# A change to a kernel

A Trainium2 kernel in raw Bass. Each change is traced through the code before it is run; then its result is given, and at the end why.

## The inputs

The reference program's inputs, by name, type and shape:

~~~text
x: float32 [8, 256, 512]
ctx_2048: float32 [8, 256, 512]
mask_1x1xSxS2_fc1: float32 [1, 1, 256, 256]
mask_Bx1xSxS2_ff1: float32 [8, 1, 256, 256]
L0_xattn_Wq: float32 [256, 256]
L0_xattn_Wk: float32 [256, 256]
L0_xattn_Wv: float32 [256, 256]
L0_xattn_Wo: float32 [256, 256]
L0_xattn_ln_q_g: float32 [256]
L0_xattn_ln_q_b: float32 [256]
L0_xattn_ln_kv_g: float32 [256]
L0_xattn_ln_kv_b: float32 [256]
L0_xattn_ffn_ln_g: float32 [256]
L0_xattn_ffn_ln_b: float32 [256]
L0_xattn_W1: float32 [256, 512]
L0_xattn_b1: float32 [512]
L0_xattn_W2: float32 [512, 256]
L0_xattn_b2: float32 [256]
L1_xattn_ln1_s: float32 [512]
L1_xattn_ln1_b: float32 [512]
L1_xattn_w_qkv: float32 [512, 1536]
L1_xattn_b_qkv: float32 [1536]
L1_xattn_w_ao: float32 [512, 512]
L1_xattn_b_ao: float32 [512]
L1_xattn_ln2_s: float32 [512]
L1_xattn_ln2_b: float32 [512]
L1_xattn_w_q: float32 [512, 512]
L1_xattn_b_q: float32 [512]
L1_xattn_w_kv: float32 [512, 1024]
L1_xattn_b_kv: float32 [1024]
L1_xattn_w_co: float32 [512, 512]
L1_xattn_b_co: float32 [512]
L1_xattn_ln3_s: float32 [512]
L1_xattn_ln3_b: float32 [512]
L1_xattn_w1: float32 [512, 2048]
L1_xattn_b1: float32 [2048]
L1_xattn_w2: float32 [2048, 512]
L1_xattn_b2: float32 [512]
~~~

## The kernel

This version passes the check below. Parts that the changes do not touch are left out, as marked.

~~~python
from contextlib import ExitStack
import concourse.bass as bass
from concourse import mybir
F32 = mybir.dt.float32
F32R = mybir.dt.float32r
BF16 = mybir.dt.bfloat16
ALU = mybir.AluOpType
ACT = mybir.ActivationFunctionType
AX_X = mybir.AxisListType.X
P = 128
BANK = 512
EPS = 1e-5
HEADS = 16
class Signal:
    def __init__(self, ctx, nc, name, per, unit=1):
        self.sem = ctx.enter_context(nc.semaphore(name))
        self.per = per
        self.unit = unit
    def at(self, b, n):
        return b * (self.per * self.unit) + n * self.unit
class Banks:
    def __init__(self, ctx, nc, name, n, read, **order):
        self.n = n
        self.tile = ctx.enter_context(nc.psum_tensor(name, [P, n, BANK], F32))
        self.read = read
        self.order = order
    def bank(self, section, use):
        return self.tile[:, self.order[section].index(use) % self.n, :]
    def claim(self, eng, section, use, b, late=False):
        at = self.order[section].index(use)
        if late and section == "steady":
            b = b + 1
        if at >= self.n:
            signal, n, is_late = self.read[self.order[section][at - self.n]]
            batch = b - 1 if is_late and section == "steady" else b
            eng.wait_ge(signal.sem, signal.at(batch, n))
        elif section != "first":
            k = at % self.n
            batch = b - 1 if section == "steady" else b
            if section == "steady":
                for i, u in list(enumerate(self.order["first"]))[::-1]:
                    if i % self.n == k:
                        signal, n, _ = self.read[u]
                        eng.wait_ge(signal.sem, signal.at(0, n))
                        break
            signal, n, is_late = [self.read[u] for i, u in enumerate(self.order["steady"]) if i % self.n == k][-1]
            eng.wait_ge(signal.sem, signal.at(batch, 0 if is_late else n))
        return self.bank(section, use)
def rowwise(v, tiles):
    return v.rearrange("(t p) -> p t", t=tiles)
def first_layer(nc, sems, x, ctx_in, pos, ident_in, W, hid, scratch_q, scratch_k, scratch_m):
    B, C, T = x.shape
    CT = C // P
    TT = T // P
    DH = C // HEADS
    F = W["W1"].shape[1]
    FT = F // P
    SCALE = float(DH) ** -0.5
    GROUP = P // 32
    NG = HEADS // GROUP
    RING = GROUP + 1
    Q_PARTS = (0, 0, 1, 1, 0, 2)
    K_PARTS = (0, 1, 0, 1, 2, 0)
    ROWS = len(Q_PARTS) * DH
    ROWS_M = ROWS + 3
    with ExitStack() as ctx:
        def sb(name, shape, dt=F32):
            return ctx.enter_context(nc.sbuf_tensor("a_" + name, shape, dt))
        def sig(name, per, unit=1):
            return Signal(sems, nc, "a_" + name, per, unit)
# ... lines 71 to 77 left out
        ident = sb("ident", [P, P])
# ... lines 79 to 107 left out
        def filled(name, per):
# ... lines 109 to 128 left out
        v_filled = sig("v_filled", 2)
# ... lines 130 to 154 left out
        front = [("tok", s, u) for s in range(2) for u in range(2)]
# ... lines 156 to 161 left out
        late = tail1 + tail2 + tail3
        read = {("m",): (m_rest, 1)}
# ... lines 164 to 172 left out
        read = {u: (*r, u in late) for u, r in read.items()}
        banks = Banks(ctx, nc, "a_d", 3, read, first=front + front2 + attn,
                      steady=front + tail1 + front2 + tail2 + tail3 + attn, last=late)
        score = ctx.enter_context(nc.psum_tensor("a_score", [P, 2, 2, BANK], F32))
        ctxp = ctx.enter_context(nc.psum_tensor("a_ctxp", [P, BANK], F32))
# ... lines 178 to 180 left out
        def _(sp):
            def load(dst, src, columns=False):
                sp.dma_start(dst, src, allow_slow_non_contiguous=columns).then_inc(weights_in.sem, 16)
            for s, src in enumerate((x, ctx_in)):
                sp.dma_start(xin[s][:], src[0].rearrange("(c p) t -> p c t", p=P)).then_inc(x_in[s].sem, 16)
# ... lines 186 to 194 left out
            def steps(b, fetch):
                if fetch:
                    for s, src in enumerate((x, ctx_in)):
                        sp.wait_ge(tok_filled[s].sem, tok_filled[s].at(b, 2))
                        sp.dma_start(xin[s][:], src[b + 1].rearrange("(c p) t -> p c t", p=P)).then_inc(x_in[s].sem, 16)
# ... lines 200 to 204 left out
                for s, (st, scr, order) in enumerate(((qst, scratch_q, Q_PARTS), (kst, scratch_k, K_PARTS))):
                    sp.wait_ge(parts_out[s].sem, parts_out[s].at(b, 3))
                    for c, part in enumerate(order):
                        sp.dma_start(st[c * DH:(c + 1) * DH, :, :],
                                     scr[b, part].rearrange("(h d) n -> d h n", d=DH)).then_inc(stacked.sem, 16)
# ... lines 210 to 229 left out
        def _(pool):
# ... lines 231 to 247 left out
            def front(b):
# ... lines 249 to 258 left out
        def _(pe_):
# ... lines 260 to 279 left out
            def front_b(sec, b):
                turn_to_channels(sec, b, 0, tokn[0])
                turn_to_channels(sec, b, 1, tokn[1])
                for s, (name, w, src) in enumerate((("q", wq, qnT), ("k", wk, kvnT))):
                    pe_.wait_ge(chan_done[s].sem, chan_done[s].at(b, CT))
                    for m in range(CT):
                        bank = banks.claim(pe_, sec, (name, m), b)
                        for k in range(CT):
                            mm = nc.tensor.matmul(bank, w[:, k, m * P:(m + 1) * P], src[:, k, :],
                                                  start=(k == 0), stop=(k == CT - 1))
                        mm.then_inc(qk_filled.sem, 1)
                for u in range(2):
                    bank = banks.claim(pe_, sec, ("v", u), b)
                    for t in range(2):
                        at = (2 * u + t) * P
                        for k in range(CT):
                            mm = nc.tensor.matmul(bank[:, t * C:(t + 1) * C], kvnT[:, k, at:at + P], wv[:, k, :],
                                                  start=(k == 0), stop=(k == CT - 1))
                    mm.then_inc(v_filled.sem, 1)
            def row_maxima(b, h):
                if h == 0:
                    pe_.wait_ge(stacked.sem, stacked.at(b, 2 * len(Q_PARTS)))
                for p in range(2):
# ... lines 303 to 306 left out
                    for j in range(2):
                        q = (2 * p + j) * P
                        mm = nc.tensor.matmul(score[:, p, j, :], qst[0:ROWS, h, q:q + P], kst[0:ROWS, h, :],
                                              start=True, stop=True)
                    mm.then_inc(score_filled.sem, 1)
# ... lines 312 to 317 left out
            def shifted_scores(b, h):
                if h == 0:
                    pe_.wait_ge(m_in.sem, m_in.at(b, 1))
                for p in range(2):
                    if h:
                        pe_.wait_ge(exp_done.sem, exp_done.at(b, 2 * h + p - 1))
                    for j in range(2):
                        k = (2 * p + j) * P
                        mm = nc.tensor.matmul(score[:, p, j, :], kst[0:ROWS_M, h, k:k + P], qst[0:ROWS_M, h, :],
                                              start=True, stop=True)
                    mm.then_inc(score_filled.sem, 1)
            def weigh_values(b, g):
# ... lines 330 to 333 left out
                for k in range(TT):
                    for j in range(GROUP):
                        h = GROUP * g + j
                        mm = nc.tensor.matmul(ctxp[32 * j:32 * j + 32, :], vaug[:, k, h, :], pt[:, h % RING, k, :],
                                              start=(k == 0), stop=(k == TT - 1), tile_position=(0, 32 * j))
                mm.then_inc(pv_done.sem, 1)
# ... lines 340 to 354 left out
            def tail_a(sec, b):
# ... lines 356 to 363 left out
                for m in range(CT):
                    bank = banks.claim(pe_, sec, ("y", m), b, late=True)
                    for k in range(CT):
                        mm = nc.tensor.matmul(bank, wo[:, k, m * P:(m + 1) * P], ctxT[:, k, :],
                                              start=(k == 0), stop=(k == CT - 1))
                    mm.then_inc(y_filled.sem, 1)
# ... lines 370 to 373 left out
            def tail_c(sec, b, m):
                if m < FT:
# ... lines 376 to 378 left out
                    for k in range(CT):
                        mm = nc.tensor.matmul(bank, w1[:, k, m * P:(m + 1) * P], hT[:, k, :],
                                              start=(k == 0), stop=(k == CT - 1))
                    mm.then_inc(f1_filled.sem, 1)
                else:
# ... lines 384 to 387 left out
                    for k in range(FT):
                        mm = nc.tensor.matmul(bank, w2[:, k, m * P:(m + 1) * P], gT[:, k, :],
                                              start=(k == 0), stop=(k == FT - 1))
                    mm.then_inc(f2_filled.sem, 1)
# ... lines 392 to 413 left out
        def _(act):
            def to_channels(sec, b, s, dst):
                for c in range(CT):
                    act.wait_ge(chan_filled[s].sem, chan_filled[s].at(b, c + 1))
                    nc.scalar.activation(dst[:, c, :], banks.bank(sec, ("chan", s, c)), ACT.Identity,
                                         bias=shifts[:, s, c:c + 1], scale=gains[:, s, c:c + 1]).then_inc(chan_done[s].sem, 1)
            def front_b(sec, b):
                act.wait_ge(r_done.sem, r_done.at(b, 0))
                to_channels(sec, b, 0, qnT)
                act.wait_ge(v_filled.sem, v_filled.at(b, 0))
# ... lines 424 to 433 left out
                for u in range(2):
                    act.wait_ge(v_filled.sem, v_filled.at(b, u + 1))
# ... lines 436 to 438 left out
            def attention(sec, b):
                act.wait_ge(m_filled.sem, m_filled.at(b, 1))
                act.wait_ge(m_out.sem, m_out.at(b, 0))
                nc.scalar.activation(mparts[:, 0, :], banks.bank(sec, ("m",))[0:HEADS, :], ACT.Copy,
                                     scale=-1.0).then_inc(m_high.sem, 1)
                for h in range(HEADS):
                    act.wait_ge(pv_done.sem, pv_done.at(b, 0 if h < RING else (h - RING) // GROUP + 1))
                    for p in range(2):
                        act.wait_ge(score_filled.sem, score_filled.at(b, 2 * HEADS + 2 * h + p + 1))
                        nc.scalar.activation(pt[:, h % RING, 2 * p:2 * p + 2, :], score[:, p, :, :], ACT.Exp,
                                             scale=SCALE).then_inc(exp_done.sem, 1)
# ... lines 450 to 457 left out
            def tail_c(sec, b):
                act.wait_ge(f2_filled.sem, f2_filled.at(b, 0))
                for m in range(FT):
                    act.wait_ge(f1_filled.sem, f1_filled.at(b, m + 1))
                    nc.scalar.activation(gT[:, m, :], banks.bank(sec, ("f1", m)), ACT.Gelu,
                                         bias=b1[:, m:m + 1]).then_inc(g_done.sem, 1)
# ... lines 464 to 477 left out
        def _(dve):
            def normalise(sec, b, s):
# ... lines 480 to 484 left out
                nc.vector.drain()
                for t in range(TT):
                    last = nc.vector.bn_aggr(mv[:, s, t, :], stats[:, s, t, :])
                nc.vector.drain()
# ... lines 489 to 517 left out
            def divide_context(sec, b, g):
                dve.wait_ge(ctx_filled.sem, ctx_filled.at(b, g + 1))
                bank = banks.bank(sec, ("ctx", g)).rearrange("p (t j c) -> p t j c", t=TT, c=32)
                nc.vector.reciprocal(rsum[:, g, :, :], bank[:, :, :, DH]).then_inc(ctx_sum.sem, 1)
# ... lines 522 to 561 left out
            nc.vector.memset(vaug[:, :, :, DH:DH + 1], 1.0).then_inc(consts.sem, 1)
# ... lines 563 to 582 left out
def attention_layer(nc, sems, hid, enc_in, masks, ident_in, W, mid_out, scratch):
    B, S, D = hid.shape
    KT = D // P
    TT = S // P
    DH = D // HEADS
    SCALE = float(DH) ** -0.5
# ... lines 589 to 592 left out
    ROWS = len(Q_PARTS) * DH
    HH = HEADS // 2
    G = 4
    NU = HEADS // G * TT
    SELF, CROSS = 0, 1
    def unit(u):
        half, rest = divmod(u, NU // 2)
        tile, four = divmod(rest, HH // G)
        return half, tile, four
    with ExitStack() as ctx:
        def sb(name, shape, dt=F32):
            return ctx.enter_context(nc.sbuf_tensor("b_" + name, shape, dt))
        def sig(name, per, unit=1):
            return Signal(sems, nc, "b_" + name, per, unit)
        wqkv = sb("wqkv", [P, KT, 3 * D])
        wkv = sb("wkv", [P, KT, 2 * D])
        wq2 = sb("wq2", [P, KT, D])
        wout = [sb(f"wout{a}", [P, KT, D]) for a in range(2)]
# ... lines 611 to 614 left out
        bkv = sb("bkv", [P, 2 * KT])
        bqs = sb("bqs", [P, 2, KT])
        bout = [sb(f"bout{a}", [P, D]) for a in range(2)]
        ident = sb("ident", [P, P])
        half = sb("half", [P, 1])
        mask = [sb(f"mask{a}", [P, TT, S]) for a in range(2)]
        minus = [sb(f"minus{a}", [P, TT, S]) for a in range(2)]
        xt = sb("xt", [P, TT, D])
        x1 = sb("x1", [P, TT, D])
        xn = sb("xn", [P, TT, D])
        enc = sb("enc", [P, TT, D])
        lnT = sb("lnT", [P, KT, S])
        encT = sb("encT", [P, KT, S])
# ... lines 628 to 631 left out
        full = sb("full", [P, KT, S])
        parts = sb("parts", [P, 2, KT, S], F32R)
        qst = sb("qst", [ROWS, 2, HH, S], F32R)
        kst = sb("kst", [ROWS, 2, HH, S], F32R)
        val = [sb(f"val{a}", [P, TT, D]) for a in range(2)]
        t = sb("t", [P, 2, G, S])
        nmax = sb("nmax", [P, NU, G])
        pr = sb("pr", [P, 2, G, S])
# ... lines 640 to 646 stand in the diff
        x_in = sig("x_in", 1, 16)
        enc_load = sig("enc_load", 1, 16)
        mask_in = sig("mask_in", 1, 16)
        set_up = sig("set_up", 1)
        minus_half = sig("minus_half", 1)
# ... lines 652 to 658 left out
        enc_filled = sig("enc_filled", 2)
        enc_done = sig("enc_done", 2)
        q_filled = [sig(f"q_filled{a}", 2) for a in range(2)]
        k_filled = [sig(f"k_filled{a}", 2) for a in range(2)]
        v_filled = [sig(f"v_filled{a}", TT) for a in range(2)]
        q_full = [sig(f"q_full{a}", KT) for a in range(2)]
        k_full = [sig(f"k_full{a}", KT) for a in range(2)]
        v_done = [sig(f"v_done{a}", TT) for a in range(2)]
        q_parts = [sig(f"q_parts{a}", 1) for a in range(2)]
        k_parts = [sig(f"k_parts{a}", 1) for a in range(2)]
        q_out = [sig(f"q_out{a}", 2, 16) for a in range(2)]
        k_out = [sig(f"k_out{a}", 2, 16) for a in range(2)]
        stacked = [[sig(f"stacked{a}{h}", 2 * len(Q_PARTS), 16) for h in range(2)] for a in range(2)]
        score_filled = [sig(f"score_filled{a}", NU) for a in range(2)]
        masked = [sig(f"masked{a}", NU) for a in range(2)]
        max_done = [sig(f"max_done{a}", NU) for a in range(2)]
        exp_done = [sig(f"exp_done{a}", NU) for a in range(2)]
        pt_filled = [sig(f"pt_filled{a}", NU * TT) for a in range(2)]
        pt_done = [sig(f"pt_done{a}", NU * TT) for a in range(2)]
        pv_done = [sig(f"pv_done{a}", NU) for a in range(2)]
        wide_done = [sig(f"wide_done{a}", NU) for a in range(2)]
        cx_done = [sig(f"cx_done{a}", NU) for a in range(2)]
        cxT_done = [sig(f"cxT_done{a}", KT) for a in range(2)]
        o_filled = [sig(f"o_filled{a}", TT) for a in range(2)]
# ... lines 683 to 703 stand in the diff
            read |= {("q", a, u): (q_full[a], 2 * u + 2) for u in range(2)}
            read |= {("k", a, u): (k_full[a], 2 * u + 2) for u in range(2)}
            read |= {("v", a, t_): (v_done[a], t_ + 1) for t_ in range(TT)}
            read |= {("pt", a, u, k): (pt_done[a], u * TT + k + 1) for u in range(NU) for k in range(TT)}
# ... lines 708 to 714 stand in the diff
        @block.sync
        def _(sp):
            def load(dst, src, columns=False):
                sp.dma_start(dst, src, allow_slow_non_contiguous=columns).then_inc(weights_in.sem, 16)
# ... lines 719 to 721 left out
            load(ident[:], ident_in)
# ... lines 723 to 727 left out
            load(bkv[:], rowwise(W["b_kv"], 2 * KT), True)
            for dst, n in ((wqkv, "w_qkv"), (wkv, "w_kv"), (wq2, "w_q"), (wout[0], "w_ao"), (wout[1], "w_co")):
                load(dst[:], W[n].rearrange("(k p) n -> p k n", p=P))
            for a, n in enumerate(("b_ao", "b_co")):
                load(bout[a][:], W[n].rearrange("(a n) -> a n", a=1).broadcast_to([P, D]))
            load(mask[0][:], tokens(masks[0][0, 0]))
            sp.dma_start(enc[:], tokens(enc_in[0])).then_inc(enc_load.sem, 16)
            sp.dma_start(mask[1][:], tokens(masks[1][0, 0])).then_inc(mask_in.sem, 16)
            def put(a, b, which):
                ready, out = (q_parts, q_out) if which == 0 else (k_parts, k_out)
# ... lines 738 to 741 left out
            def stack(a, b, h, kinds=(0, 1), first=False):
                if a == SELF:
                    if not first:
                        sp.wait_ge(score_filled[CROSS].sem, score_filled[CROSS].at(b - 1, (h + 1) * NU // 2))
                else:
                    sp.wait_ge(score_filled[SELF].sem, score_filled[SELF].at(b, (h + 1) * NU // 2))
                for which, (out, st, order) in enumerate(((q_out, qst, Q_PARTS), (k_out, kst, K_PARTS))):
# ... lines 749 to 751 left out
                    for c, part in enumerate(order):
                        sp.dma_start(st[c * DH:(c + 1) * DH, h, :, :].bitcast(F32),
                                     scratch[a][which][b, part, h * HH * DH:(h + 1) * HH * DH, :].rearrange(
                                         "(h d) n -> d h n", d=DH)).then_inc(stacked[a][h].sem, 16)
# ... lines 756 to 758 left out
            def late_steps(b, more):
# ... lines 760 to 763 left out
                if more:
                    sp.wait_ge(enc_filled.sem, enc_filled.at(b, 2))
                    sp.dma_start(enc[:], tokens(enc_in[b + 1])).then_inc(enc_load.sem, 16)
                stack(CROSS, b, 0, (1,))
                stack(CROSS, b, 1, (1,))
                put(CROSS, b, 0)
                stack(CROSS, b, 0, (0,))
                stack(CROSS, b, 1, (0,))
                if more:
                    front_puts(b + 1)
                    stack(SELF, b + 1, 0)
                    stack(SELF, b + 1, 1)
                    sp.wait_ge(max_done[CROSS].sem, max_done[CROSS].at(b, NU))
# ... lines 777 to 780 left out
            stack(SELF, 0, 0, first=True)
            stack(SELF, 0, 1, first=True)
# ... lines 783 to 787 left out
        def _(pool):
# ... lines 789 to 791 left out
            def rsqrt(b, a):
                pool.wait_ge(var_done[a].sem, var_done[a].at(b, 1))
                nc.gpsimd.tensor_tensor(rstd[:, a, :], vare[:, a, :], half[:].broadcast_to([P, TT]),
                                        ALU.pow).then_inc(rstd_done[a].sem, 1)
            def add_bias(b, a, x):
                pool.wait_ge(xn_done[a].sem, xn_done[a].at(b, 1))
                nc.gpsimd.tensor_tensor(x[:], x[:], bout[a][:].unsqueeze(1).broadcast_to([P, TT, D]),
# ... lines 799 to 803 left out
                add_bias(i, 1, x1)
                rsqrt(i + 1, 0)
                add_bias(i + 1, 0, xt)
            rsqrt(B - 1, 1)
# ... lines 808 to 815 stand in the diff
                            k = 2 * u + j
# ... lines 817 to 838 stand in the diff
            def front_project(sec, b):
# ... lines 840 to 852 stand in the diff
                if u % (NU // 2) == 0:
                    pe.wait_ge(stacked[a][h].sem, stacked[a][h].at(b, 2 * len(Q_PARTS)))
                if u >= 2:
                    pe.wait_ge(masked[a].sem, masked[a].at(b, u - 1))
                elif a == CROSS:
                    pe.wait_ge(masked[SELF].sem, masked[SELF].at(b, NU - 1 + u))
                elif not first:
                    pe.wait_ge(masked[CROSS].sem, masked[CROSS].at(b - 1, NU - 1 + u))
                for j in range(G):
                    hh = four * G + j
                    mm = nc.tensor.matmul(score[:, u % 2, j // 2, (j % 2) * S:(j % 2 + 1) * S],
# ... lines 864 to 870 stand in the diff
                        bank = banks.claim(pe, sec, ("pt", a, u, k), b, late=True)
                        for j in range(G):
                            last = nc.tensor.transpose(bank[:, j * P:(j + 1) * P], pr[:, u % 2, j, k * P:(k + 1) * P], ident[:])
                        last.then_inc(pt_filled[a].sem, 1)
                def weigh(u):
                    h, q, four = unit(u)
                    pe.wait_ge(pt_done[a].sem, pt_done[a].at(b, (u + 1) * TT))
                    if u == 0:
                        pe.wait_ge(v_done[a].sem, v_done[a].at(b, TT))
                    bank = banks.claim(pe, sec, ("w", a, u), b, late=True)
                    for k in range(TT):
                        for j in range(G):
                            head = (h * HH + four * G + j) * DH
                            nc.tensor.matmul(bank[j * DH:(j + 1) * DH, 0:P], val[a][:, k, head:head + DH],
                                             pt[:, u % 2, k, j * P:(j + 1) * P],
                                             start=(k == 0), stop=(k == TT - 1), tile_position=(0, j * DH))
                    pe.wait_ge(wide_done[a].sem, wide_done[a].at(b, u + 1))
                    mm = nc.tensor.transpose(bank[:, P:2 * P], wide[:, u % 2].rearrange("p a b -> p (a b)"), ident[:])
                    mm.then_inc(pv_done[a].sem, 1)
                for u in range(NU):
                    if u + 2 < NU:
                        scores(b, a, u + 2)
# ... lines 893 to 898 stand in the diff
                by_token(sec, b, ("o", a), wout[a], 0, cxT, o_filled[a], True)
            def second(sec, b):
                pe.wait_ge(xn_done[1].sem, xn_done[1].at(b, 1))
                turn(sec, b, ("turn", 1), xn, turn_filled[1])
                pe.wait_ge(ln_done[1].sem, ln_done[1].at(b, KT))
                project(sec, b, ("q", 1), wq2, 0, lnT, q_filled[1], True)
            pe.wait_ge(weights_in.sem, 16 * WEIGHTS)
            front_turn("first", 0)
            front_project("first", 0)
            front_values("first", 0)
# ... lines 909 to 915 stand in the diff
                if more:
                    front_turn(sec, b + 1)
                    front_project(sec, b + 1)
# ... lines 919 to 929 stand in the diff
            late_steps("last", B - 1, False)
        @block.scalar
        def _(act):
            def turned(sec, b, a):
                for k in range(KT):
                    act.wait_ge(turn_filled[a].sem, turn_filled[a].at(b, k // 2 + 1))
# ... lines 936 to 943 stand in the diff
                                         bias=bias[:, k:k + 1], scale=scale).then_inc(done[a].sem, 1)
            def front(sec, b, first):
                if not first:
                    act.wait_ge(q_filled[1].sem, q_filled[1].at(b - 1, 2))
                turned(sec, b, 0)
                if not first:
                    act.wait_ge(q_parts[1].sem, q_parts[1].at(b - 1, 1))
# ... lines 951 to 968 stand in the diff
                    act.wait_ge(pt_filled[a].sem, pt_filled[a].at(b, (u - 1) * TT))
                elif a == CROSS:
                    act.wait_ge(pt_filled[SELF].sem, pt_filled[SELF].at(b, (NU - 1 + u) * TT))
                elif not first:
                    act.wait_ge(pt_filled[CROSS].sem, pt_filled[CROSS].at(b - 1, (NU - 1 + u) * TT))
                for j in range(G):
# ... lines 975 to 981 stand in the diff
                        if k == 0:
                            if u >= 2:
                                act.wait_ge(pv_done[a].sem, pv_done[a].at(b, u - 1))
                        nc.scalar.activation(pt[:, u % 2, k, :], banks.bank(sec, ("pt", a, u, k)), ACT.Copy).then_inc(pt_done[a].sem, 1)
                exponentials(b, a, 1)
                for u in range(NU):
# ... lines 988 to 993 stand in the diff
                    act.wait_ge(cx_done[a].sem, cx_done[a].at(b, k // 2 * (NU // 2) + NU // 2 - 1 + k % 2))
                    nc.scalar.activation(cxT[:, k, :], cxT[:, k, :], ACT.Identity, bias=bias[:, k:k + 1]).then_inc(cxT_done[a].sem, 1)
            def second(sec, b):
                turned(sec, b, 1)
                act.wait_ge(k_parts[1].sem, k_parts[1].at(b, 1))
                biased(sec, b, "q", 1, q_filled, q_full, bqs[:, 1, :], SCALE)
            act.wait_ge(weights_in.sem, 16 * WEIGHTS)
            act.wait_ge(set_up.sem, 2)
            front("first", 0, True)
# ... lines 1003 to 1020 stand in the diff
            late_steps("last", B - 1, False)
        @block.vector
        def _(dve):
            def normalise(b, a, x):
                for t_ in range(TT):
                    nc.vector.bn_stats(stats[:, a, t_, :], x[:, t_, :])
                nc.vector.drain()
                for t_ in range(TT):
                    last = nc.vector.bn_aggr(mv[:, a, t_, :], stats[:, a, t_, :])
                nc.vector.drain()
                nc.vector.tensor_scalar(vare[:, a, :], mv[:, a, :, 1], EPS, None, ALU.add).then_inc(var_done[a].sem, 1)
            def apply(b, a, x):
                dve.wait_ge(rstd_done[a].sem, rstd_done[a].at(b, 1))
                for t_ in range(TT):
                    last = nc.vector.tensor_scalar(xn[:, t_, :], x[:, t_, :], mv[:, a, t_, 0:1], rstd[:, a, t_:t_ + 1],
                                                   ALU.subtract, ALU.mult)
                last.then_inc(xn_done[a].sem, 1)
            def split(b, full_done, ready, out, out_count):
                dve.wait_ge(full_done.sem, full_done.at(b, KT))
                if out is not None:
                    dve.wait_ge(out.sem, out_count)
                nc.vector.tensor_copy(parts[:, 0], full[:])
                nc.vector.drain()
                nc.vector.tensor_tensor(parts[:, 1], full[:], parts[:, 0].bitcast(F32), ALU.subtract).then_inc(ready.sem, 1)
# ... lines 1045 to 1051 left out
            def front_split(b, first):
                if first:
                    split(b, q_full[0], q_parts[0], None, 0)
                else:
                    split(b, q_full[0], q_parts[0], q_out[1], q_out[1].at(b - 1, 2))
                split(b, k_full[0], k_parts[0], q_out[0], q_out[0].at(b, 2))
            def negative(b):
                nc.vector.tensor_scalar(minus[1][:], mask[1][:], 1.0, MASKED, ALU.subtract, ALU.mult).then_inc(minus_done.sem, 1)
            def soften(b, a, u, first=False):
                h, q, four = unit(u)
# ... lines 1062 to 1064 left out
                elif a == CROSS:
                    dve.wait_ge(exp_done[SELF].sem, exp_done[SELF].at(b, NU - 1 + u))
                elif not first:
                    dve.wait_ge(exp_done[CROSS].sem, exp_done[CROSS].at(b - 1, NU - 1 + u))
                nc.vector.tensor_tensor(t[:, u % 2], score[:, u % 2].rearrange("p x (y n) -> p (x y) n", y=2),
                                        mask[a][:, q, :].unsqueeze(1).broadcast_to([P, G, S]), ALU.mult).then_inc(masked[a].sem, 1)
                nc.vector.drain()
                for j in range(G):
                    last = nc.vector.tensor_tensor_reduce(t[:, u % 2, j, :], t[:, u % 2, j, :], minus[a][:, q, :], -1.0, HUGE,
                                                          ALU.add, ALU.min, accum_out=nmax[:, u, j:j + 1])
                last.then_inc(max_done[a].sem, 1)
            def attend(sec, b, a):
                def invert(u):
                    dve.wait_ge(exp_done[a].sem, exp_done[a].at(b, u + 1))
                    nc.vector.reciprocal(inverse[:, u, :], esum[:, u, :])
                    nc.vector.drain()
                    nc.vector.tensor_copy(wide[:, u % 2], inverse[:, u, :].unsqueeze(2).broadcast_to([P, G, DH])).then_inc(wide_done[a].sem, 1)
                def divide(u):
                    h, q, four = unit(u)
                    dve.wait_ge(pv_done[a].sem, pv_done[a].at(b, u + 1))
# ... lines 1085 to 1099 stand in the diff
            def output(sec, b, a):
                dve.wait_ge(x_biased[a].sem, x_biased[a].at(b, 1))
                if a == SELF:
                    dve.wait_ge(x_out.sem, x_out.at(b, 0))
                x = xt if a == SELF else x1
                for t_ in range(TT):
                    dve.wait_ge(o_filled[a].sem, o_filled[a].at(b, t_ + 1))
                    nc.vector.tensor_tensor(x1[:, t_, :], banks.bank(sec, ("o", a, t_)), x[:, t_, :], ALU.add).then_inc(x_done[a].sem, 1)
# ... lines 1108 to 1117 left out
            front_apply(0, True)
            front_split(0, True)
            soften(0, SELF, 0, first=True)
            soften(0, SELF, 1, first=True)
            def late_steps(sec, b, more):
# ... lines 1123 to 1129 stand in the diff
                    front_norm(b + 1)
                split(b, q_full[1], q_parts[1], k_out[1], k_out[1].at(b, 2))
                if more:
                    front_apply(b + 1, False)
                    front_split(b + 1, False)
                dve.wait_ge(minus_done.sem, minus_done.at(b, 1))
                soften(b, CROSS, 0)
                soften(b, CROSS, 1)
                attend(sec, b, CROSS)
                if more:
                    soften(b + 1, SELF, 0)
                    soften(b + 1, SELF, 1)
                output(sec, b, CROSS)
            with dve.Fori(0, B - 1) as i:
                late_steps("steady", i, True)
            late_steps("last", B - 1, False)
def network_layer(nc, sems, mid_in, ident_in, W, out):
    B, S, D = mid_in.shape
    KT = D // P
    TT = S // P
    F = W["w1"].shape[1]
    FT = F // P
    with ExitStack() as ctx:
        def sb(name, shape, dt=F32):
            return ctx.enter_context(nc.sbuf_tensor("c_" + name, shape, dt))
        def sig(name, per, unit=1):
            return Signal(sems, nc, "c_" + name, per, unit)
        w1 = sb("w1", [P, KT, F])
        w2 = sb("w2", [P, FT, D])
# ... lines 1159 to 1161 left out
        b2 = sb("b2", [P, D])
        ident = sb("ident", [P, P])
        half = sb("half", [P, 1])
        xt = sb("xt", [P, TT, D])
        xn = sb("xn", [P, TT, D])
        xb = sb("xb", [P, TT, D])
# ... lines 1168 to 1171 left out
        lnT = sb("lnT", [P, KT, S])
# ... lines 1173 to 1192 left out
        read = {("turn", u): (ln_done, 2 * u + 2, False) for u in range(2)}
        read |= {("f1", u): (g_done, 2 * u + 2, True) for u in range(FT // 2)}
        read |= {("f2", t_): (res_done, t_ + 1, True) for t_ in range(TT)}
        banks = Banks(ctx, nc, "c_d", 6, read, first=turns, steady=ups + turns + downs, last=ups + downs)
# ... lines 1197 to 1200 left out
        def _(sp):
            def load(dst, src, columns=False):
                sp.dma_start(dst, src, allow_slow_non_contiguous=columns).then_inc(weights_in.sem, 16)
# ... lines 1204 to 1221 left out
        def _(pool):
# ... lines 1223 to 1225 left out
            with pool.Fori(0, B) as b:
                pool.wait_ge(var_done.sem, var_done.at(b, 1))
                nc.gpsimd.tensor_tensor(rstd[:], vare[:], half[:].broadcast_to([P, TT]), ALU.pow).then_inc(rstd_done.sem, 1)
                pool.wait_ge(xn_done.sem, xn_done.at(b, 1))
                pool.wait_ge(res_done.sem, res_done.at(b, 0))
                nc.gpsimd.tensor_tensor(xb[:], xt[:], b2[:].unsqueeze(1).broadcast_to([P, TT, D]), ALU.add).then_inc(xb_done.sem, 1)
        @block.tensor
        def _(pe):
            def turn(sec, b):
                pe.wait_ge(xn_done.sem, xn_done.at(b, 1))
                for u in range(2):
                    bank = banks.claim(pe, sec, ("turn", u), b)
                    for j in range(2):
                        for t_ in range(TT):
                            k = 2 * u + j
                            last = nc.tensor.transpose(bank[:, (j * TT + t_) * P:(j * TT + t_ + 1) * P],
                                                       xn[:, t_, k * P:(k + 1) * P], ident[:])
                    last.then_inc(turn_filled.sem, 1)
            def up(sec, b):
                pe.wait_ge(ln_done.sem, ln_done.at(b, KT))
                for u in range(FT // 2):
                    bank = banks.claim(pe, sec, ("f1", u), b, late=True)
                    for j in range(2):
                        m = (2 * u + j) * P
                        for k in range(KT):
                            mm = nc.tensor.matmul(bank[:, j * S:(j + 1) * S], w1[:, k, m:m + P], lnT[:, k, :],
                                                  start=(k == 0), stop=(k == KT - 1))
                    mm.then_inc(f1_filled.sem, 1)
            def down(sec, b):
                pe.wait_ge(g_done.sem, g_done.at(b, FT))
                for t_ in range(TT):
                    bank = banks.claim(pe, sec, ("f2", t_), b, late=True)
                    for k in range(FT):
                        mm = nc.tensor.matmul(bank, gT[:, k, t_ * P:(t_ + 1) * P], w2[:, k, :],
                                              start=(k == 0), stop=(k == FT - 1))
                    mm.then_inc(f2_filled.sem, 1)
# ... lines 1262 to 1271 left out
        def _(act):
            def turned(sec, b):
                act.wait_ge(f1_filled.sem, f1_filled.at(b, 0))
                for k in range(KT):
                    act.wait_ge(turn_filled.sem, turn_filled.at(b, k // 2 + 1))
                    nc.scalar.activation(lnT[:, k, :], banks.bank(sec, ("turn", k // 2))[:, (k % 2) * S:(k % 2 + 1) * S],
                                         ACT.Identity, bias=shift[:, k:k + 1], scale=gain[:, k:k + 1]).then_inc(ln_done.sem, 1)
            def gelu(sec, b):
                act.wait_ge(f2_filled.sem, f2_filled.at(b, 0))
                for m in range(FT):
                    act.wait_ge(f1_filled.sem, f1_filled.at(b, m // 2 + 1))
                    nc.scalar.activation(gT[:, m, :], banks.bank(sec, ("f1", m // 2))[:, (m % 2) * S:(m % 2 + 1) * S],
                                         ACT.Gelu_apprx_tanh, bias=b1[:, m:m + 1]).then_inc(g_done.sem, 1)
# ... lines 1285 to 1291 left out
        def _(dve):
            def normalise(b):
# ... lines 1294 to 1296 left out
                nc.vector.drain()
                for t_ in range(TT):
                    last = nc.vector.bn_aggr(mv[:, t_, :], stats[:, t_, :])
                nc.vector.drain()
# ... lines 1301 to 1307 left out
            def add(sec, b):
                dve.wait_ge(xb_done.sem, xb_done.at(b, 1))
                dve.wait_ge(x_out.sem, x_out.at(b, 0))
                for t_ in range(TT):
                    dve.wait_ge(f2_filled.sem, f2_filled.at(b, t_ + 1))
                    nc.vector.tensor_tensor(res[:, t_, :], banks.bank(sec, ("f2", t_)), xb[:, t_, :], ALU.add).then_inc(res_done.sem, 1)
# ... lines 1314 to 1323 left out
def build(nc, a, out):
    x = a["x"]
    B, C, T = x.shape
# ... lines 1327 to 1367 left out
~~~

## The check

Each version is built for the chip and then run in the instruction-level simulator with its race detector on. The run must end, and the outputs must be finite and agree with the reference within bounds. A version can fail by a data race, a semaphore race, a deadlock, NaN or inf, wrong values, a read of memory that it has not written, or a refusal by the build. The simulator fills memory that was never written with NaN and refuses most reads of bytes that still belong to an earlier tile.

## Change 1, to the kernel above

~~~diff
--- before.py
+++ after.py
@@ -640,7 +640,6 @@
         esum = sb("esum", [P, NU, G])
         inverse = sb("inverse", [P, NU, G])
         wide = sb("wide", [P, 2, G, DH])
-        spread = sb("spread", [P, 2, P])
         pt = sb("pt", [P, 2, TT, G * P])
         cxT = sb("cxT", [P, KT, S])
         weights_in = sig("weights_in", 1, 16)
@@ -683,21 +682,24 @@
         x_done = [sig(f"x_done{a}", TT) for a in range(2)]
         x_out = sig("x_out", 1, 16)
         front = [("turn", 0, u) for u in range(2)] + [("q", 0, u) for u in range(2)]
-        front += [("k", 0, u) for u in range(2)] + [("v", 0, t_) for t_ in range(TT)]
-        encode = [("enc", u) for u in range(2)]
-        encode += [("k", 1, u) for u in range(2)] + [("v", 1, t_) for t_ in range(TT)]
-        def attend_uses(a):
+        front += [("k", 0, u) for u in range(2)]
+        front_values = [("v", 0, t_) for t_ in range(TT)]
+        encode = [("v", 1, t_) for t_ in range(TT)]
+        def attend_uses(a, fill):
             uses = []
             for u in range(NU):
                 uses += [("pt", a, u, k) for k in range(TT)] + ([("w", a, u - 1)] if u else [])
+                uses += [f for f, at in fill.items() if at == u]
             return uses + [("w", a, NU - 1)]
+        SELF_FILL = {("enc", 0): 0, ("enc", 1): 1, ("k", 1, 0): 2, ("k", 1, 1): 4}
+        CROSS_FILL = {("v", 0, 0): 1, ("v", 0, 1): 3}
         def output_uses(a):
             return [("o", a, t_) for t_ in range(TT)]
         second = [("turn", 1, u) for u in range(2)] + [("q", 1, u) for u in range(2)]
-        before = attend_uses(0) + output_uses(0) + encode + second
-        late = before + attend_uses(1) + output_uses(1)
+        before = attend_uses(0, SELF_FILL) + output_uses(0) + encode + second
+        late = before + attend_uses(1, {}) + output_uses(1)
         order_last = late
-        order_steady = before + front + attend_uses(1) + output_uses(1)
+        order_steady = before + front + attend_uses(1, CROSS_FILL) + output_uses(1)
         read = {("enc", u): (enc_done, u + 1) for u in range(2)}
         for a in range(2):
             read |= {("turn", a, u): (ln_done[a], 2 * u + 2) for u in range(2)}
@@ -708,7 +710,7 @@
             read |= {("w", a, u): (cx_done[a], u + 1) for u in range(NU)}
             read |= {("o", a, t_): (x_done[a], t_ + 1) for t_ in range(TT)}
         read = {u: (*r, u in late) for u, r in read.items()}
-        banks = Banks(ctx, nc, "b_d", 4, read, first=front, steady=order_steady, last=order_last)
+        banks = Banks(ctx, nc, "b_d", 4, read, first=front + front_values, steady=order_steady, last=order_last)
         score = ctx.enter_context(nc.psum_tensor("b_score", [P, 2, 2, BANK], F32))
         WEIGHTS = 16
         block = ctx.enter_context(nc.Block())
@@ -808,8 +810,8 @@
             add_bias(B - 1, 1, x1)
         @block.tensor
         def _(pe):
-            def turn(sec, b, use, src, filled):
-                for u in range(2):
+            def turn(sec, b, use, src, filled, us=range(2)):
+                for u in us:
                     bank = banks.claim(pe, sec, use + (u,), b, late=use != ("turn", 0))
                     for j in range(2):
                         for t_ in range(TT):
@@ -817,22 +819,25 @@
                             last = nc.tensor.transpose(bank[:, (j * TT + t_) * P:(j * TT + t_ + 1) * P],
                                                        src[:, t_, k * P:(k + 1) * P], ident[:])
                     last.then_inc(filled.sem, 1)
-            def project(sec, b, use, w, col, src, filled, is_late):
-                for u in range(2):
-                    bank = banks.claim(pe, sec, use + (u,), b, late=is_late)
-                    for j in range(2):
-                        m = col + (2 * u + j) * P
-                        for k in range(KT):
-                            mm = nc.tensor.matmul(bank[:, j * S:(j + 1) * S], w[:, k, m:m + P], src[:, k, :],
-                                                  start=(k == 0), stop=(k == KT - 1))
-                    mm.then_inc(filled.sem, 1)
-            def by_token(sec, b, use, w, col, src, filled, is_late):
-                for t_ in range(TT):
-                    bank = banks.claim(pe, sec, use + (t_,), b, late=is_late)
+            def project(sec, b, use, w, col, src, filled, is_late, steps=range(4)):
+                for n in steps:
+                    u, j = divmod(n, 2)
+                    bank = banks.claim(pe, sec, use + (u,), b, late=is_late) if j == 0 else banks.bank(sec, use + (u,))
+                    m = col + n * P
                     for k in range(KT):
+                        mm = nc.tensor.matmul(bank[:, j * S:(j + 1) * S], w[:, k, m:m + P], src[:, k, :],
+                                              start=(k == 0), stop=(k == KT - 1))
+                    if j == 1:
+                        mm.then_inc(filled.sem, 1)
+            def by_token(sec, b, use, w, col, src, filled, is_late, steps=range(2 * TT)):
+                for n in steps:
+                    t_, j = divmod(n, 2)
+                    bank = banks.claim(pe, sec, use + (t_,), b, late=is_late) if j == 0 else banks.bank(sec, use + (t_,))
+                    for k in range(j * KT // 2, (j + 1) * KT // 2):
                         mm = nc.tensor.matmul(bank, src[:, k, t_ * P:(t_ + 1) * P], w[:, k, col:col + D],
                                               start=(k == 0), stop=(k == KT - 1))
-                    mm.then_inc(filled.sem, 1)
+                    if j == 1:
+                        mm.then_inc(filled.sem, 1)
             def front_turn(sec, b):
                 pe.wait_ge(xn_done[0].sem, xn_done[0].at(b, 1))
                 turn(sec, b, ("turn", 0), xn, turn_filled[0])
@@ -840,13 +845,21 @@
                 pe.wait_ge(ln_done[0].sem, ln_done[0].at(b, KT))
                 project(sec, b, ("q", 0), wqkv, 0, lnT, q_filled[0], False)
                 project(sec, b, ("k", 0), wqkv, D, lnT, k_filled[0], False)
-            def front_values(sec, b):
-                by_token(sec, b, ("v", 0), wqkv, 2 * D, lnT, v_filled[0], False)
+            def front_values(sec, b, steps=range(2 * TT)):
+                by_token(sec, b, ("v", 0), wqkv, 2 * D, lnT, v_filled[0], False, steps)
+            def self_fill(sec, b, u):
+                if u < 2:
+                    if u == 0:
+                        pe.wait_ge(enc_load.sem, enc_load.at(b, 1))
+                    turn(sec, b, ("enc",), enc, enc_filled, (u,))
+                elif u < 6:
+                    if u == 2:
+                        pe.wait_ge(enc_done.sem, enc_done.at(b, 2))
+                    project(sec, b, ("k", 1), wkv, 0, encT, k_filled[1], True, (u - 2,))
+            def cross_fill(sec, b, u):
+                if 1 <= u < 5:
+                    front_values(sec, b, (u - 1,))
             def encode(sec, b):
-                pe.wait_ge(enc_load.sem, enc_load.at(b, 1))
-                turn(sec, b, ("enc",), enc, enc_filled)
-                pe.wait_ge(enc_done.sem, enc_done.at(b, 2))
-                project(sec, b, ("k", 1), wkv, 0, encT, k_filled[1], True)
                 by_token(sec, b, ("v", 1), wkv, D, encT, v_filled[1], True)
             def scores(b, a, u, first=False):
                 h, q, four = unit(u)
@@ -864,7 +877,7 @@
                                           qst[:, h, hh, q * P:(q + 1) * P], kst[:, h, hh, :],
                                           start=True, stop=True)
                 mm.then_inc(score_filled[a].sem, 1)
-            def attend(sec, b, a):
+            def attend(sec, b, a, fill=None, fill_b=None):
                 def turn_probs(u):
                     pe.wait_ge(exp_done[a].sem, exp_done[a].at(b, u + 1))
                     for k in range(TT):
@@ -893,6 +906,8 @@
                     turn_probs(u)
                     if u:
                         weigh(u - 1)
+                    if fill:
+                        fill(sec, fill_b, u)
                 weigh(NU - 1)
             def output(sec, b, a):
                 pe.wait_ge(cxT_done[a].sem, cxT_done[a].at(b, KT))
@@ -909,7 +924,7 @@
             scores(0, SELF, 0, first=True)
             scores(0, SELF, 1, first=True)
             def late_steps(sec, b, more):
-                attend(sec, b, SELF)
+                attend(sec, b, SELF, self_fill, b)
                 output(sec, b, SELF)
                 encode(sec, b)
                 second(sec, b)
@@ -919,11 +934,11 @@
                 scores(b, CROSS, 0)
                 scores(b, CROSS, 1)
                 if more:
-                    front_values(sec, b + 1)
-                attend(sec, b, CROSS)
-                if more:
+                    attend(sec, b, CROSS, cross_fill, b + 1)
                     scores(b + 1, SELF, 0)
                     scores(b + 1, SELF, 1)
+                else:
+                    attend(sec, b, CROSS)
                 output(sec, b, CROSS)
             with pe.Fori(0, B - 1) as i:
                 late_steps("steady", i, True)
@@ -936,8 +951,8 @@
                     bank = banks.bank(sec, ("turn", a, k // 2))
                     nc.scalar.activation(lnT[:, k, :], bank[:, (k % 2) * S:(k % 2 + 1) * S], ACT.Identity,
                                          bias=shifts[:, a, k:k + 1], scale=gains[:, a, k:k + 1]).then_inc(ln_done[a].sem, 1)
-            def biased(sec, b, use, a, filled, done, bias, scale):
-                for k in range(KT):
+            def biased(sec, b, use, a, filled, done, bias, scale, tiles=range(KT)):
+                for k in tiles:
                     act.wait_ge(filled[a].sem, filled[a].at(b, k // 2 + 1))
                     bank = banks.bank(sec, (use, a, k // 2))
                     nc.scalar.activation(full[:, k, :], bank[:, (k % 2) * S:(k % 2 + 1) * S], ACT.Identity,
@@ -951,18 +966,22 @@
                 biased(sec, b, "q", 0, q_filled, q_full, bqs[:, 0, :], SCALE)
                 act.wait_ge(q_parts[0].sem, q_parts[0].at(b, 1))
                 biased(sec, b, "k", 0, k_filled, k_full, bqkv[:, KT:2 * KT], 1.0)
-            def values(sec, b, a):
-                for t_ in range(TT):
+            def values(sec, b, a, tiles=range(TT)):
+                for t_ in tiles:
                     act.wait_ge(v_filled[a].sem, v_filled[a].at(b, t_ + 1))
                     nc.scalar.activation(val[a][:, t_, :], banks.bank(sec, ("v", a, t_)), ACT.Copy).then_inc(v_done[a].sem, 1)
-            def encode(sec, b):
-                for u in range(2):
+            def self_fill(sec, b, u):
+                if u < 2:
                     act.wait_ge(enc_filled.sem, enc_filled.at(b, u + 1))
                     nc.scalar.activation(encT[:, 2 * u:2 * u + 2, :], banks.bank(sec, ("enc", u)).rearrange("p (k n) -> p k n", k=2),
                                          ACT.Copy).then_inc(enc_done.sem, 1)
-                act.wait_ge(k_parts[0].sem, k_parts[0].at(b, 1))
-                biased(sec, b, "k", 1, k_filled, k_full, bkv[:, 0:KT], 1.0)
-                values(sec, b, 1)
+                elif u in (3, 5):
+                    if u == 3:
+                        act.wait_ge(k_parts[0].sem, k_parts[0].at(b, 1))
+                    biased(sec, b, "k", 1, k_filled, k_full, bkv[:, 0:KT], 1.0, (u - 3, u - 2))
+            def cross_fill(sec, b, u):
+                if u in (2, 4):
+                    values(sec, b, 0, (u // 2 - 1,))
             def exponentials(b, a, u, first=False):
                 act.wait_ge(max_done[a].sem, max_done[a].at(b, u + 1))
                 if u >= 2:
@@ -975,7 +994,7 @@
                     last = nc.scalar.activation(pr[:, u % 2, j, :], t[:, u % 2, j, :], ACT.Exp, scale=-1.0,
                                                 bias=nmax[:, u, j:j + 1], accum_out=esum[:, u, j:j + 1])
                 last.then_inc(exp_done[a].sem, 1)
-            def attend(sec, b, a):
+            def attend(sec, b, a, fill=None, fill_b=None):
                 def keep(u):
                     for k in range(TT):
                         act.wait_ge(pt_filled[a].sem, pt_filled[a].at(b, u * TT + k + 1))
@@ -988,6 +1007,8 @@
                     keep(u)
                     if u + 2 < NU:
                         exponentials(b, a, u + 2)
+                    if fill:
+                        fill(sec, fill_b, u)
             def output(sec, b, a):
                 bias = bqkv[:, 2 * KT:3 * KT] if a == SELF else bkv[:, KT:2 * KT]
                 for k in range(KT):
@@ -1003,18 +1024,18 @@
             values("first", 0, 0)
             exponentials(0, SELF, 0, first=True)
             def late_steps(sec, b, more):
-                attend(sec, b, SELF)
+                attend(sec, b, SELF, self_fill, b)
                 output(sec, b, SELF)
-                encode(sec, b)
+                values(sec, b, 1)
                 second(sec, b)
                 if more:
                     front(sec, b + 1, False)
                 exponentials(b, CROSS, 0)
                 if more:
-                    values(sec, b + 1, 0)
-                attend(sec, b, CROSS)
-                if more:
+                    attend(sec, b, CROSS, cross_fill, b + 1)
                     exponentials(b + 1, SELF, 0)
+                else:
+                    attend(sec, b, CROSS)
                 output(sec, b, CROSS)
             with act.Fori(0, B - 1) as i:
                 late_steps("steady", i, True)
@@ -1085,15 +1106,15 @@
                     if u == 0 and a == CROSS:
                         dve.wait_ge(o_filled[SELF].sem, o_filled[SELF].at(b, TT))
                     bank = banks.bank(sec, ("w", a, u))
-                    nc.vector.tensor_copy(spread[:, u % 2, :], bank[:, P:2 * P])
-                    nc.vector.drain()
-                    nc.vector.tensor_tensor(cxT[:, 2 * h + four, q * P:(q + 1) * P], bank[:, 0:P], spread[:, u % 2, :],
+                    nc.vector.tensor_tensor(cxT[:, 2 * h + four, q * P:(q + 1) * P], bank[:, 0:P], bank[:, P:2 * P],
                                             ALU.mult).then_inc(cx_done[a].sem, 1)
                 invert(0)
                 for u in range(2, NU):
                     soften(b, a, u)
                     divide(u - 2)
                     invert(u - 1)
+                if a == SELF:
+                    split(b, k_full[1], k_parts[1], k_out[0], k_out[0].at(b, 2))
                 divide(NU - 2)
                 invert(NU - 1)
                 divide(NU - 1)
@@ -1123,7 +1144,6 @@
                 attend(sec, b, SELF)
                 output(sec, b, SELF)
                 second_norm(b)
-                split(b, k_full[1], k_parts[1], k_out[0], k_out[0].at(b, 2))
                 dve.wait_ge(mask_in.sem, mask_in.at(b, 1))
                 negative(b)
                 if more:
~~~

### Trace

1. The hunks, in order.
   - The SBUF tensor `spread` is dropped.
   - The PSUM use order of `b_d` (4 banks) is rewritten. `enc` and `("k",1,·)` move into SELF attention, and `("v",0,·)` moves into CROSS attention. `Banks(...)` gets `first=front + front_values`.
   - PE: `turn`, `project` and `by_token` take step lists. `self_fill` and `cross_fill` are new, and `attend` takes a fill.
   - PE `late_steps`: `front_values` leaves the top level.
   - ACT: `biased` and `values` take tiles, matching fills are added, and `encode` becomes `values(sec, b, 1)`.
   - DVE `divide`: the copy through `spread` and its drain go, and the multiply reads `bank[:, P:2 * P]`.
   - DVE: the split of `k_full[1]` moves into SELF `attend`, ahead of `divide(NU - 2)`.

2. Sizes. The paired bank slices `(j * TT + t_) * P` and `j * S` fit a 512-column bank with S = 256, TT = 2, D = 512 and KT = 4. `NU = HEADS // G * TT` = 8. Removing `spread` only frees SBUF.

3. Does the claim order on PE match the list? SELF list: u=0 gives pt, pt, enc0 (0-2). u=1 gives pt, pt, w0, enc1 (3-6). u=2 gives pt, pt, w1, k0 (7-10). u=3 gives pt, pt, w2 (11-13). u=4 gives pt, pt, w3, k1 (14-17). u=5 gives 18-20, u=6 gives 21-23, u=7 gives 24-26, and w7 is 27. PE runs `turn_probs(u)`, `weigh(u - 1)`, then the fill. `project` claims only at `j == 0`, so steps n=0 and n=2 claim at u=2 and u=4. The orders match. In CROSS, v0 is claimed at u=1 and v1 at u=3, as `CROSS_FILL` says.

4. Can the bank of a half-finished projection be taken? k0 at 10 is bank 2. The next user is 14 (pt of u=4), which waits `k_full[1]` >= 4b+2. ACT reaches that in its fill at u=3, and PE issued the second half at its own u=3. k1 at 17 is reused by 21 (pt of u=6), behind `k_full[1]` >= 4b+4, from ACT u=5 after PE u=5. In CROSS, v0 stands at 47 and is reused at 51 (pt of u=3), behind `v_done[0]` at (b+1, 1). v1 stands at 54 and is reused at 58 (pt of u=5). ACT delivers those at u=2 and u=4. No bank is taken early.

5. Are the batch numbers right across the fill? `cross_fill` passes b+1 with late=False. At 47 the predecessor 43 is late, so batch = (b+1)-1 = b. At 51 late=True raises b to b+1, and the predecessor is not late, so batch is b+1. Both are right. The steady list has 16+8+2+4+2+2+2+2+6+16+8+2 = 70 entries. The next trip begins at bank 0, and `claim` then looks up the last steady user of each bank (68, 69, 66, 67). With `at(batch, 0)` this demands that the earlier batch be complete. The last section drops `CROSS_FILL` both in its list and in `attend(sec, b, CROSS)`.

6. Can ACT and PE block each other? ACT's fill(3) follows keep(3) and exponentials(5). The latter needs soften(5), which needs scores(5) from PE u=3, plus divide(2) and invert(3) ahead of it on DVE. divide(2) needs weigh(2), also at PE u=3. PE waits for ACT's fill only at u=4. ACT fill(5) needs soften(7), and ahead of it divide(4) from PE u=5; PE waits at u=6. At the first trip, enc1 at 6 needs `enc_done` b·2+1. ACT gives it after exponentials(2), which needs scores(2) from PE u=0. No cycle appears.

7. Does the moved split block DVE? It waits `k_full[1]` at (b, 4), ACT's fill(5), and `k_out[0]` at (b, 2), the earlier SELF output DMA. By then DVE has done divides 0-5 and inverts 0-6. ACT fill(5) needs no later divide. PE's w6 at 26 reuses 22 and needs `wide_done` 7, already given. w7 needs invert(7), after the split. The split can therefore finish, and PE proceeds. The SP lines 760-763 are left out and are not guessed at.

8. Are `full`, `parts`, `encT` and `lnT` overwritten early? ACT waits `k_parts[0]` before writing `full` at u=3, and `second` waits `k_parts[1]` before the next write. `parts` is guarded by `k_out[0]`. `encT` is rewritten only after the batch's `enc_filled`, raised behind the previous batch's value matmuls on PE. The Trainium skill states that matmuls start and complete in program order. `lnT` is rewritten by `second` behind `turn_filled[1]`, after the v0 steps on PE.

9. Does splitting `by_token` lose its accumulation? j=0 covers k=0,1 with start at k=0, and j=1 covers k=2,3. Everything between goes to other banks. The Trainium skill's PSUM page says a `first_mm` matmul clears bits only in the bank it writes, so v0's partial sum survives the interleaved transposes.

10. Are the operands of the changed divide legal? The new line is `nc.vector.tensor_tensor(cxT[...], bank[:, 0:P], bank[:, P:2 * P], ALU.mult)`, with `bank = banks.bank(sec, ("w", a, u))`. `Banks.tile` is a `psum_tensor`, so both tensor inputs are PSUM. The bytes exist: PE's weigh writes columns 0-127, its transpose of `wide` writes 128-255, and DVE waits `pv_done` u+1. Ordering is sound, and no drain is missing since `spread` is gone.

11. Is a second PSUM tensor input accepted? The Trainium skill's PSUM page says a VectorE instruction may take at most one tensor input from PSUM; given two, the second reads as zeros and no error is reported. The exceptions are pointer scalars and the match pairs. A [128,128] block is neither. The removed `spread` copy had kept the second input in SBUF. With unit 0 of SELF in batch 0, `bank[:, P:2P]` holds 1/sum per head row, yet the multiplier read is 0, so `cxT[:, 0, 0:128]` becomes 0. The same happens for all 8 units, both attentions and every batch.

12. What follows from zeros? ACT adds `bias[:, k:k+1]` to `cxT`, and the output projection then carries only bias. The attention contribution disappears from `x1` while every number stays finite. No semaphore depends on data, so the run ends.

13. Weighing. The fill schedule, bank claims and moved split all close. One fault remains, certain on every schedule: the two-PSUM-input multiply. The cited statement describes a silent zero rather than a refusal, so wrong values is the leading forecast. A refusal by the build over the operand pair is second, since the rule forbids it. A simulator that reads both inputs normally would let the version through.

Verdict before the run: it gives wrong values (chance of passing: 15 in 100).

### Result

The version was refused by the build.

~~~text
AssertionError: tensor_tensor: in0 and in1 cannot both be in PSUM; an instruction reads at most one non-scalar input from PSUM (copy one to SBUF first)
  line 1164, in _: late_steps("steady", i, True)
  line 1144, in late_steps: attend(sec, b, SELF)
  line 1114, in attend: divide(u - 2)
  line 1109, in divide: nc.vector.tensor_tensor(cxT[:, 2 * h + four, q * P:(q + 1) * P], bank[:, 0:P], bank[:, P:2 * P],
~~~

## Trying a fix

Step 11 found this fault: the message's in0 and in1 are `bank[:, 0:P]` and `bank[:, P:2 * P]` on line 1109, reached through line 1114's `divide(u - 2)`. The build refuses the pair instead of yielding zeros. One operand needs an SBUF copy, so `spread` and its drain return.

~~~diff
--- before.py
+++ after.py
@@ -641,4 +641,5 @@
         inverse = sb("inverse", [P, NU, G])
         wide = sb("wide", [P, 2, G, DH])
+        spread = sb("spread", [P, 2, P])
         pt = sb("pt", [P, 2, TT, G * P])
         cxT = sb("cxT", [P, KT, S])
@@ -1107,5 +1108,7 @@
                         dve.wait_ge(o_filled[SELF].sem, o_filled[SELF].at(b, TT))
                     bank = banks.bank(sec, ("w", a, u))
-                    nc.vector.tensor_tensor(cxT[:, 2 * h + four, q * P:(q + 1) * P], bank[:, 0:P], bank[:, P:2 * P],
+                    nc.vector.tensor_copy(spread[:, u % 2, :], bank[:, P:2 * P])
+                    nc.vector.drain()
+                    nc.vector.tensor_tensor(cxT[:, 2 * h + four, q * P:(q + 1) * P], bank[:, 0:P], spread[:, u % 2, :],
                                             ALU.mult).then_inc(cx_done[a].sem, 1)
                 invert(0)
~~~

The multiply now has one PSUM input and one SBUF input, and the drain orders the copy before it. `spread` returns at the size that fitted before, 1 KiB per partition. The refusal came before any simulation, so the fills, the bank order and the early split of `k_full[1]` are still unproved. Their waits recount without a cycle or an early reuse, so passing is likely. Chance of passing: 86 in 100.

The patched version passed the check.

The run confirms that one SBUF operand lifts the refusal and that the moved fills and the early split pass together; the patched version was not run on a chip. The patch cures the fault, for the check as well. It gives up the change's removal of the copy, the drain and `spread`. Copying `bank[:, 0:P]` to SBUF instead would be another place to mend; no run tested that.

## Why change 1 failed

The deciding rule is that a VectorE instruction takes at most one tensor input from PSUM. The Trainium skill's page on PSUM states it, and this builder enforces it with an assertion while the instruction is being made. A slice P columns wide is no per-partition scalar. Before the change, the copy into `spread` put the second factor in SBUF, and the drain ordered that copy before the multiply.

On a chip. The build refuses this version, so no program exists and nothing reaches a chip.

The trace in hindsight. Steps 10 and 11 reached the right line and the right rule, so only the way of failing was missed. Step 10 asked whether the operands were legal but ended with `Ordering is sound`, which does not answer that. Step 11 then took a sentence about what two PSUM inputs give when executed and assumed that such an instruction gets past the builder. Step 12 traced values through `cxT`, and `the run ends`, for a program that does not exist. Step 13 ranked the refusal second on the same assumption.

The printed code had what was needed to find the fault, though not that the builder asserts the rule. Both operands are static slices of one `psum_tensor`, so the fault is visible from the operands alone, and the check lists `a refusal by the build` among the ways to fail.

Steps 3 to 7, on the bank claims, the fills and the moved split, hold when recounted on the printed lines: 28 SELF entries, 70 in the steady list, and the reuses at 14, 21, 51 and 58. The patched version kept all of these and passed. The lines of the sync engine that raise `k_out[0]` are left out, so that the moved split's wait on it is met rests on that passing run and not on the recount; the same holds for the fix's forecast that no cycle arises.

To carry over. When a change alters where an input of a two-input VectorE instruction lives, as by removing a PSUM-to-SBUF copy, check which memory each tensor input now lives in. If both are PSUM, neither is a per-partition scalar and the instruction is not in one of the match pairs that step 11 excepts, the rule is broken. For `tensor_tensor`, forecast a refusal by this builder before tracing any values; the message shows the assertion for that instruction only.
